# A change to a kernel

A Trainium2 kernel in raw Bass. Each change is traced through the code before it is run; then its result is given, and at the end why.

## The inputs

The reference program's inputs, by name, type and shape:

~~~text
x: float32 [16, 64, 256]
ctx_768: float32 [16, 1024, 192]
L0_xattn_Wq: float32 [256, 256]
L0_xattn_bq: float32 [256]
L0_xattn_Wk: float32 [256, 192]
L0_xattn_bk: float32 [256]
L0_xattn_Wv: float32 [256, 192]
L0_xattn_bv: float32 [256]
L0_attn_w_qkv: float32 [256, 768]
L0_attn_ln_w: float32 [256]
L0_attn_w_proj: float32 [256, 256]
L0_ffn_gate_w: float32 [8, 256]
L0_ffn_w1: float32 [8, 256, 704]
L0_ffn_w2: float32 [8, 704, 256]
L0_ffn_w3: float32 [8, 256, 704]
L0_ffn_sw1: float32 [256, 384]
L0_ffn_sw2: float32 [384, 256]
L0_ffn_sw3: float32 [256, 384]
L1_xattn_Wq: float32 [256, 256]
L1_xattn_bq: float32 [256]
L1_xattn_Wkv: float32 [512, 192]
L1_xattn_bkv: float32 [512]
L1_xattn_Wo: float32 [256, 256]
L1_xattn_bo: float32 [256]
L1_attn_attention_mask: int32 [4, 512]
L1_attn_ln_attn_g: float32 [256]
L1_attn_ln_attn_b: float32 [256]
L1_attn_Wq: float32 [256, 256]
L1_attn_bq: float32 [256]
L1_attn_Wk: float32 [256, 256]
L1_attn_bk: float32 [256]
L1_attn_Wv: float32 [256, 256]
L1_attn_bv: float32 [256]
L1_attn_ln_conv_g: float32 [256]
L1_attn_ln_conv_b: float32 [256]
L1_attn_conv_w: float32 [256, 64, 4]
L1_attn_conv_b: float32 [256]
L1_attn_ln_boom_g: float32 [256]
L1_attn_ln_boom_b: float32 [256]
L1_attn_Wb: float32 [1024, 256]
L1_attn_bb: float32 [1024]
L1_attn_Wu: float32 [256, 1024]
L1_attn_bu: float32 [256]
L1_ffn_router_W: float32 [256, 8]
L1_ffn_router_b: float32 [8]
L1_ffn_W1: float32 [8, 256, 1024]
L1_ffn_b1: float32 [8, 1024]
L1_ffn_W2: float32 [8, 1024, 256]
L1_ffn_b2: float32 [8, 256]
L2_xattn_Wq: float32 [256, 512]
L2_xattn_Wk: float32 [192, 512]
L2_xattn_Wv: float32 [192, 512]
L2_xattn_Wo: float32 [512, 256]
L2_xattn_bo: float32 [256]
L2_attn_theta_log: float32 [128]
L2_attn_nu_log: float32 [128]
L2_attn_gamma_log: float32 [128]
L2_attn_B_re: float32 [128, 256]
L2_attn_B_im: float32 [128, 256]
L2_attn_C_re: float32 [256, 128]
L2_attn_C_im: float32 [256, 128]
L2_attn_D: float32 [256]
L2_ffn_Wg: float32 [256, 8]
L2_ffn_bg: float32 [8]
L2_ffn_W1: float32 [8, 256, 1024]
L2_ffn_W2: float32 [8, 256, 1024]
L2_ffn_W3: float32 [8, 1024, 256]
L3_xattn_Wq: float32 [256, 512]
L3_xattn_Wk: float32 [192, 512]
L3_xattn_Wv: float32 [192, 512]
L3_xattn_Wo: float32 [512, 256]
L3_xattn_bo: float32 [256]
L3_attn_in_proj_w: float32 [256, 1024]
L3_attn_conv_w: float32 [512, 1, 3]
L3_attn_conv_b: float32 [512]
L3_attn_x_proj_w: float32 [512, 544]
L3_attn_dt_proj_w: float32 [512, 512]
L3_attn_dt_proj_b: float32 [512]
L3_attn_out_proj_w: float32 [512, 256]
L3_attn_A_log: float32 [512, 16]
L3_attn_D_param: float32 [512]
L3_ffn_k0: bool [512, 1024]
L3_ffn_k1: bool [1024, 1024]
L3_ffn_k2: bool [1024, 256]
L3_ffn_s0: float32 []
L3_ffn_s1: float32 []
L3_ffn_s2: float32 []
~~~

## The kernel

This version passes the check below. Parts that the changes do not touch are left out, as marked.

~~~python
import concourse.bass as bass
from concourse import mybir
from contextlib import ExitStack
F32 = mybir.dt.float32
F32R = mybir.dt.float32r
U8 = mybir.dt.uint8
I32 = mybir.dt.int32
ALU = mybir.AluOpType
ACT = mybir.ActivationFunctionType
AX = mybir.AxisListType
P = 128
B, S, D = 16, 64, 256
T = B * S
NT = T // P
DC = D // P
SK, CC = 1024, 192
C1 = CC - P
KT = SK // P
HALF = 512
HT = NT // 2
# ... lines 21 to 23 left out
class Chip:
# ... lines 25 to 57 left out
    def load_far(self, sync, loads):
        for to, source in loads:
            sync.dma_start(to, source).then_inc(self.far, 16)
        self.far_loads += len(loads)
    def wait_far(self, eng):
        if self.far_loads:
            eng.wait_ge(self.far, 16 * self.far_loads)
class Stage:
    def __init__(self, chip):
        self.chip, self.nc = chip, chip.nc
# ... lines 68 to 77 left out
    def sbuf(self, *shape, dtype=F32):
        self.chip.names = n = self.chip.names + 1
        return self.stack.enter_context(self.nc.sbuf_tensor(f"buf{n}", list(shape), dtype))
    def psum(self, *shape):
        self.chip.names = n = self.chip.names + 1
        return self.stack.enter_context(self.nc.psum_tensor(f"acc{n}", list(shape), F32))
    def sems(self, n):
        return [self.mine.pop() for _ in range(n)]
# ... lines 86 to 95 left out
    def __init__(self, eng, sem, base=0):
        self.eng, self.sem, self.base, self.n = eng, sem, base, 0
# ... lines 98 to 101 left out
class Statistics:
    def __init__(self, chip, st, src, twice=False, ahead=False):
        self.src, self.twice, self.n, self.ahead = src, twice, chip.norm, ahead
        self.measured, self.rooted = st.sems(2)
        self.raw = st.sbuf(P, NT, 6)
    def tile(self, dve, j):
        n = self.n
        if self.ahead and j == NT - 1:
            return
        dve.bn_stats(self.raw[:, j, :], self.src[:, j, :]).then_inc(self.measured, 1)
        dve.wait_ge(self.measured, 2 * j + 1)
        dve.bn_aggr(n.mv[:, j, :], self.raw[:, j, :]).then_inc(self.measured, 1)
    def close(self, dve):
        if self.ahead:
            return
        n, c = self.n, Chain(dve, self.measured, 2 * NT)
        dve.wait_ge(self.rooted, 1)
        c.link(dve.reciprocal(n.rstd[:, :], n.std[:, :]))
        if self.twice:
            c.link(dve.tensor_tensor(n.var[:, :], n.mv[:, :, 1], n.rstd[:, :], ALU.mult))
            c.link(dve.tensor_tensor(n.var[:, :], n.var[:, :], n.rstd[:, :], ALU.mult))
        c.link(dve.scalar_tensor_tensor(out=n.shift[:, :], in0=n.mv[:, :, 0], scalar=-1.0, in1=n.rstd[:, :],
                                        op0=ALU.mult, op1=ALU.mult))
        if self.twice:
            dve.wait_ge(self.rooted, 2)
            c.link(dve.reciprocal(n.rstd2[:, :], n.std[:, :]))
            c.link(dve.tensor_tensor(n.rstd2[:, :], n.rstd2[:, :], n.rstd[:, :], ALU.mult))
            c.link(dve.scalar_tensor_tensor(out=n.shift2[:, :], in0=n.mv[:, :, 0], scalar=-1.0, in1=n.rstd2[:, :],
                                            op0=ALU.mult, op1=ALU.mult))
    def root(self, act):
        n = self.n
        if self.ahead:
            act.wait_ge(self.measured, 2)
            act.activation(n.std[:, 0:1], n.mv[:, 0, 1:2], ACT.Sqrt, bias=n.eps[:, 0:1])
            return
        act.wait_ge(self.measured, 2 * NT)
        act.activation(n.std[:, :], n.mv[:, :, 1], ACT.Sqrt, bias=n.eps[:, 0:1]).then_inc(self.rooted, 1)
        if self.twice:
            act.wait_ge(self.measured, 2 * NT + 3)
            act.activation(n.std[:, :], n.var[:, :], ACT.Sqrt, bias=n.eps[:, 0:1]).then_inc(self.rooted, 1)
class Ahead:
    def __init__(self, chip, st, statistics, keep, tiles):
        self.chip, self.statistics, self.keep, self.tiles = chip, statistics, keep, tiles
        self.links = 0
        self.rooted, self.inverted, self.normed, self.turned = st.sems(4)
        chip.normed_tiles = tiles
# ... lines 148 to 159 left out
    def root(self, act, j):
        n = self.chip.norm
        act.wait_ge(self.statistics.measured, 2 * j + 2)
        act.activation(n.std[:, j:j + 1], n.mv[:, j, 1:2], ACT.Sqrt, bias=n.eps[:, 0:1]).then_inc(self.rooted, 1)
# ... lines 164 to 179 left out
    def copy(self, act, acc, dst, gain=None):
# ... lines 181 to 186 left out
class FirstHalf:
    def __init__(self, chip, st, statistics, keep, dst, banks):
        self.chip, self.statistics, self.keep, self.dst, self.banks = chip, statistics, keep, dst, banks
        self.scaled, self.by_act, self.by_dve, self.turned = st.sems(4)
        chip.normed_tiles = HT
# ... lines 192 to 211 left out
    def on_scalar(self, act, meanwhile=None):
        n, src = self.chip.norm, self.statistics.src
        def root(x):
            at = slice(2 * x, 2 * x + 2)
            act.wait_ge(self.statistics.measured, 4 * x + 4)
            act.activation(n.std[:, at], n.mv[:, at, 1], ACT.Sqrt, bias=n.eps[:, 0:1]).then_inc(self.statistics.rooted, 1)
# ... lines 218 to 239 left out
        self.chip, self.landed = chip, landed
    def one_tile(self, dve, c, X, j):
        chip, n = self.chip, self.chip.norm
# ... lines 243 to 270 left out
class StepWeights:
    def __init__(self, chip, sb, w):
        C = 4
        self.x_part, self.dt = sb(P, C, HALF), sb(P, C, HALF)
        self.loads = [(self.x_part[:, :, :], w["L3_attn_x_proj_wT"]), (self.dt[:, :, :], w["L3_attn_dt_proj_w"])]
        self.filled, self.copied, self.kept = chip.step_filled, chip.step_copied, chip.step_kept
    def products(self, pe, banks, units):
        C = 4
# ... lines 279 to 291 left out
class FirstKeys:
    UNITS = 6
# ... lines 294 to 338 left out
def idle_products(chip, pe, acc, n):
    for _ in range(n):
        pe.matmul(acc[:, 0:D], chip.ident[:, :], chip.zeros[:, :], start=True, stop=True)
# ... lines 342 to 347 left out
        self.first, self.both, self.dve_copied, self.act_copied = first, both, dve_copied, act_copied
# ... lines 349 to 357 left out
def normed_jobs(chip, src, keep, dst, ident, jobs, loads=(), gain=None, twice=False, sets=(), setup=None, early=None,
# ... lines 359 to 362 left out
    first, chip.normed_tiles = chip.normed_tiles, 0
    late, chip.late = chip.late, None
# ... lines 365 to 367 left out
        by_scalar, by_vector, both, nbanks = LATE_BY_SCALAR, LATE_BY_VECTOR, True, nbanks + DC
    elif first:
        by_scalar, by_vector = (), tuple(range(first, NT))
    with Stage(chip) as st:
# ... lines 372 to 377 left out
        statistics = Statistics(chip, st, stats, ahead=ahead is not None) if stats is not None else None
# ... lines 379 to 395 left out
        work = own(st, turned, banks, features, act_steps, statistics, next_norm) if own is not None else {}
# ... lines 397 to 405 left out
        def source(c, h):
            acc = turned[c][h][:, :]
# ... lines 408 to 547 left out
def matmul_jobs(chip, jobs, loads, setup=None, nbanks=6, then=None, stats=None, twice=False, ahead=(), also=None, first=None,
                between=None):
# ... lines 550 to 559 left out
        statistics = Statistics(chip, st, stats, twice=twice) if stats is not None else None
# ... lines 561 to 631 left out
def copy_out(dst):
    def write(eng, acc):
        return eng.copy(dst, acc) if is_scalar_engine(eng) else eng.tensor_copy(dst, acc)
# ... lines 635 to 637 left out
def halves(h):
    return slice(h * HALF, (h + 1) * HALF)
# ... lines 640 to 644 left out
        self.chip = chip
# ... lines 646 to 654 left out
        chip, par = self.chip, self.par
# ... lines 656 to 700 left out
def lru(chip, X, xn, xnT, ident, w, front, ahead):
# ... lines 702 to 704 left out
    with ExitStack() as es:
# ... lines 706 to 716 left out
        def recurrence(st, turned, banks, features, act_steps, statistics, next_norm):
            driven, steps, turned_back, read_out, added = st.sems(5)
# ... lines 719 to 797 left out
def buffers(chip, es):
    def sb(*shape, dtype=F32):
        chip.names = n = chip.names + 1
        return es.enter_context(chip.nc.sbuf_tensor(f"buf{n}", list(shape), dtype))
    return sb
def tile(j):
    return slice(j * P, (j + 1) * P)
# ... lines 805 to 807 left out
def binary_mlp(chip, X, xn, xnT, ident, w, front, ahead):
# ... lines 809 to 811 left out
    with ExitStack() as es:
# ... lines 813 to 926 left out
        work = {}
# ... lines 928 to 941 left out
def conv_pool_mlp(chip, X, xn, xnT, ident, w, front, ahead):
# ... lines 943 to 946 left out
    with ExitStack() as es:
# ... lines 948 to 953 left out
        with ExitStack() as inner:
# ... lines 955 to 961 left out
            def convolved(st, turned, banks, features, act_steps, statistics, next_norm):
                biased, filled, summed = st.sems(3)
# ... lines 964 to 993 left out
        def pooled(st, turned, banks, features, act_steps, statistics, next_norm):
# ... lines 995 to 998 left out
            projected, evicted, queries_pooled, keyed, keys_pooled, valued, added = st.sems(7)
# ... lines 1000 to 1081 left out
        work = {}
        normed_jobs(chip, H, xn, aT, ident, [], gain=gains[:, 1], stats=H, ahead=xn, own=pooled,
                    then={"act": lambda act, done: work["act"](act)})
        g = sb(P, FC, T)
        jobs = []
        for h in range(2):
            for m in range(FC):
                def write(eng, acc, m=m, h=h):
                    return eng.activation(g[:, m, halves(h)], acc, ACT.Gelu, bias=bb[:, m:m + 1])
# ... lines 1091 to 1094 left out
        normed_jobs(chip, H, xn, aT, ident, jobs, gain=gains[:, 2], rest_at=2, own=add_bias)
        jobs = []
        for j in range(NT):
            def write(eng, acc, j=j):
                if j == 0:
                    eng.wait_ge(chip.last_bias_added, 1)
                eng.tensor_tensor(X[:, j, :], X[:, j, :], H[:, j, :], ALU.add).then_inc(chip.folded, 1)
                eng.wait_ge(chip.folded, j + 1)
                return eng.tensor_tensor(X[:, j, :], X[:, j, :], acc, ALU.add)
            jobs.append(([(g[:, k, tile(j)], Wu[:, k, :]) for k in range(FC)], (P, D), "dve", write))
        matmul_jobs(chip, jobs, [], stats=X, ahead=ahead)
E = 8
def peeled(eng, n, first=1, last=0):
# ... lines 1108 to 1114 left out
def gate_products(chip, X, xn, xnT, ident, gate, gate_bias, logits, loads):
    jobs = []
    for j in range(NT):
        def write(eng, acc, j=j):
            if gate_bias is None:
                return eng.tensor_copy(logits[:, j, :], acc)
            return eng.tensor_tensor(logits[:, j, :], acc, gate_bias, ALU.add)
        jobs.append((j // 4, [(xnT[:, k, tile(j)], gate[:, k, :]) for k in range(DC)], (P, E), "dve", write))
    normed_jobs(chip, X, xn, xnT, ident, jobs, loads=loads, both=True, then={"dve": lambda dve, done: chip.wait_far(dve)})
# ... lines 1124 to 1128 left out
        self.both = self.all_by_expert[:, :, :].rearrange("p e j -> p j e")
# ... lines 1130 to 1197 left out
def routed_experts(chip, X, xn, xnT, ident, logits, K, tables, width, gated, loads_of, ahead, shared=None, step=None, first_kv=None):
# ... lines 1199 to 1205 left out
    with ExitStack() as es:
# ... lines 1207 to 1239 left out
        with Stage(chip) as st:
# ... lines 1241 to 1259 left out
            steps, ranked, numbered, placed, tabled, shifted, exp_done = st.sems(7)
# ... lines 1261 to 1585 left out
SHARED = 384
def shared_and_routed_front(chip, w):
    gate, s1, s3, s2 = front_views(chip, (DC, E), (DC, SHARED), (DC, SHARED), (SHARED // P, D))
    return (gate, s1, s3, s2), [(gate[:, :, :], w["gate_w"]), (s1[:, :, :], w["sw1"]), (s3[:, :, :], w["sw3"]),
                                (s2[:, :, :], w["sw2"])]
def shared_and_routed(chip, X, xn, xnT, ident, w, front, ahead):
    HID = 704
    gate, s1, s3, s2 = front
# ... lines 1594 to 1607 left out
        routed_experts(chip, X, xn, xnT, ident, logits, 2, tables, HID, True, loads_of, ahead, (s1, s3, s2, hid_s), first_kv=chip.first_kv)
def top1_experts_front(chip, w):
    gate, gb = front_views(chip, (DC, E), (E,))
    return (gate, gb), [(gate[:, :, :], w["router_W"]), (gb, w["router_b"].rearrange("o e -> (o e)").partition_broadcast(P))]
def top1_experts(chip, X, xn, xnT, ident, w, front, ahead):
    gate, gb = front
# ... lines 1614 to 1624 left out
        routed_experts(chip, X, xn, xnT, ident, logits, 1, tables, 1024, False, loads_of, ahead, step=chip.step_parts)
def capacity_experts_front(chip, w):
    gate, gb = front_views(chip, (DC, E), (E,))
# ... lines 1628 to 1631 left out
        self.chip, self.w = chip, w
# ... lines 1633 to 1639 left out
def capacity_experts(chip, X, xn, xnT, ident, w, front, ahead):
# ... lines 1641 to 1648 left out
    with ExitStack() as es:
        sb = buffers(chip, es)
        gate, gb = front
# ... lines 1652 to 1913 left out
def one_head_xattn(chip, X, xn, xnT, ident, w, front, ahead):
    nc = chip.nc
    PAIRS, RING = NT, 4
    with ExitStack() as es:
# ... lines 1918 to 1942 left out
        jobs = []
        for h in range(2):
            for n, dst in enumerate((q0, q1)):
                def write(eng, acc, n=n, to=dst[:, halves(h)]):
                    if is_scalar_engine(eng):
                        return eng.activation(to, acc, ACT.Identity, bias=weights.bias[:, n:n + 1])
                    return eng.tensor_scalar(to, acc, weights.bias[:, n:n + 1], None, ALU.add)
# ... lines 1950 to 1960 left out
        with Stage(chip) as st:
# ... lines 1962 to 1970 left out
            acc_y = st.psum(P, HALF)
# ... lines 1972 to 1989 left out
            def _(pe):
# ... lines 1991 to 2037 left out
                for i in range(PAIRS + 3):
                    if i < PAIRS:
                        scores(i)
                    if i == PAIRS + 2:
                        pe.wait_ge(exp_done, PAIRS - 1)
# ... lines 2043 to 2058 left out
            def _(act):
                chip.phases.sines(act)
                def exponent(p):
# ... lines 2062 to 2064 left out
                    act.activation(probs[p % 2][:, :], acc_s[p % 2][:, :], ACT.Exp, bias=shift[:, p:p + 1],
                                   accum_out=total[:, p:p + 1]).then_inc(exp_done, 1)
# ... lines 2067 to 2081 left out
            def _(dve):
                def largest(p):
# ... lines 2084 to 2087 left out
                    dve.scalar_tensor_tensor(out=shift[:, v], in0=negmax[:, v], scalar=of_bias[:, v], in1=of_bias[:, v],
                                             op0=ALU.subtract, op1=ALU.add).then_inc(shift_ready, 1)
# ... lines 2090 to 2102 left out
                def add(p):
                    dve.wait_ge(y_filled, p + 1)
                    dve.tensor_tensor(X[:, p, :], X[:, p, :], acc_y[:, 0:D], ALU.add).then_inc(added, 1)
                    dve.wait_ge(added, p + 1)
                    statistics.tile(dve, p)
                dve.memset(m1[C1:C1 + 1, :], 1.0).then_inc(ones_ready, 1)
                for i in range(PAIRS + 3):
# ... lines 2110 to 2115 left out
                    if 2 <= i <= PAIRS + 1:
                        dve.wait_ge(exp_done, i - 1)
# ... lines 2118 to 2121 left out
        self.chip = chip
# ... lines 2123 to 2155 left out
def load_tokens(chip, X, ident, w, load_first, load_later, weights):
    with Stage(chip) as st:
        spread, filled, phases_in = st.sems(3)
        acc_whole, acc_rest = st.psum(P, DC, 2 * P), st.psum(P, HALF)
        acc_row, acc_bias = acc_rest[:, 0:D], acc_rest[:, D:D + DC + 1]
        zeroed, eps_set, ident_in = st.sems(3)
        x_in = st.sems(4)
        spare = st.psum(P, HALF)
        statistics = Statistics(chip, st, X)
# ... lines 2165 to 2207 left out
def attend_eight(chip, X, xn, xnT, q0, q1, Wv0, Wv1, Wo, bias, first, w, ident, ahead):
# ... lines 2209 to 2213 left out
    with Stage(chip) as st:
# ... lines 2215 to 2225 left out
        acc_y = acc_v[:, 0:2, :].rearrange("p i t -> p (i t)")
        spare = acc_v.rearrange("p i t -> p (i t)")
        keys_in, ctx_in = st.sems(2), st.sems(2)
        (scored, part_most, most_ready, most_turned, top_ready, top_spread, spread_copied, shifted, exp_done, adding,
         partial_ready, summed, inverse_ready, mixed, mixed_copied, values_filled, values_ready, y_filled, added,
         biased, ones_ready) = st.sems(21)
        statistics = Statistics(chip, st, X, ahead=True)
# ... lines 2233 to 2254 left out
        def _(pool):
# ... lines 2256 to 2258 left out
            for p in range(PAIRS):
                t = probsT[p % 2]
                for n in range(2):
                    pool.wait_ge(exp_done, 2 * p + n + 1)
# ... lines 2263 to 2267 left out
                if p >= 2:
                    pool.wait_ge(summed, p - 1)
# ... lines 2270 to 2276 left out
        def _(pe):
# ... lines 2278 to 2307 left out
            def mix_wide(p, following):
# ... lines 2309 to 2315 left out
                for n in range(KT):
                    if n % 4 == 0:
                        pe.wait_ge(exp_done, 2 * p + n // 4 + 1)
# ... lines 2319 to 2331 left out
            def add_up(p):
# ... lines 2333 to 2343 left out
                ins.then_inc(summed, 1)
            def project_values(g):
                pe.wait_ge(mixed_copied, 4 * g + 4)
                if g:
                    pe.wait_ge(added, g)
# ... lines 2349 to 2356 left out
            def project_out(g):
                pe.wait_ge(values_ready, g + 1)
                for i in range(HEADS // 2):
                    ins = pe.matmul(acc_y, values[:, i, :], Wo[:, i, :], start=(i == 0), stop=(i == HEADS // 2 - 1))
                ins.then_inc(y_filled, 1)
# ... lines 2362 to 2387 left out
        def _(act):
# ... lines 2389 to 2393 left out
            def exponent(p, n):
                t = probsT[p % 2][:, 4 * n:4 * n + 4, :]
                act.wait_ge(shifted, 2 * p + n + 1)
                act.activation(t, t, ACT.Exp).then_inc(exp_done, 1)
# ... lines 2398 to 2420 left out
        def _(dve):
# ... lines 2422 to 2439 left out
            def invert(g, x):
                at = slice(x * S, x * S + S)
                dve.wait_ge(summed, 4 * g + 2 * x + 2)
# ... lines 2443 to 2447 left out
            def add(g):
# ... lines 2449 to 2451 left out
                dve.tensor_tensor(X[:, g, :], X[:, g, :], acc_y, ALU.add).then_inc(added, 1)
                dve.wait_ge(added, g + 1)
# ... lines 2454 to 2470 left out
def eight_head_xattn(chip, X, xn, xnT, ident, w, Wq, ahead):
    HEADS, DH = 8, 64
    INNER = HEADS * DH
    MC = INNER // P
    with ExitStack() as es:
        sb = buffers(chip, es)
        q0, q1 = sb(P, B, HEADS, S), sb(P, B, HEADS, S)
        Wv0, Wv1, Wo, bias = sb(P, MC, P), sb(P, MC, P), sb(P, MC, D), sb(P, D)
# ... lines 2479 to 2486 left out
        with ExitStack() as inner:
# ... lines 2488 to 2490 left out
            for h in range(2):
                for m in range(MC):
                    def write(eng, acc, m=m, h=h):
                        dst = qT[:, m, halves(h)]
                        if is_scalar_engine(eng):
                            return eng.activation(dst, acc, ACT.Copy, scale=DH ** -0.5)
                        return eng.tensor_scalar(dst, acc, DH ** -0.5, None, ALU.mult)
# ... lines 2498 to 2500 left out
            for i in range(MC):
                for t, qd in enumerate((q0, q1)):
                    for h in range(2):
                        for e in range(2):
                            at = slice(e * DH, e * DH + DH)
                            def write(eng, acc, qd=qd, n=2 * i + e, h=h):
                                dst = qd[:, 8 * h:8 * h + 8, n, :]
                                src = acc.rearrange("p (b s) -> p b s", s=S)
                                return eng.copy(dst, src) if is_scalar_engine(eng) else eng.tensor_copy(dst, src)
# ... lines 2510 to 2520 left out
def sixteen_head_xattn(chip, X, xn, xnT, ident, w, front, ahead):
    nc = chip.nc
    HEADS, DH = 16, 16
# ... lines 2524 to 2526 left out
    UNITS = 4
    HT = KT // 2
    with ExitStack() as es:
# ... lines 2530 to 2534 left out
        Wo, bias, bv = sb(P, DC, D), sb(P, D), sb(P, DC)
# ... lines 2536 to 2545 left out
        jobs = []
        for h in range(2):
            for m in range(DC):
                def write(eng, acc, m=m, h=h):
                    src = acc.rearrange("p (b s) -> p b s", s=S)
                    for t in range(2):
                        dst = a[:, 8 * h:8 * h + 8, m, t, :]
                        if is_scalar_engine(eng):
                            ins = eng.activation(dst, src, ACT.Identity, bias=shift[:, m, t:t + 1], scale=side[:, t:t + 1])
                        else:
                            ins = eng.tensor_scalar(dst, src, bq[:, m:m + 1], side[:, t:t + 1], ALU.add, ALU.mult)
                    return ins
# ... lines 2558 to 2563 left out
        with Stage(chip) as st:
# ... lines 2565 to 2578 left out
            acc_o, acc_scale, acc_y = acc_oy[:, 0:2 * P], acc_oy[:, 2 * P:4 * P], acc_oy[:, 2 * P:4 * P]
            ctx_in = st.sems(2)
            (scored, max_ready, exp_done, turned, copied_by_dve, copied_by_act, mixed, low_ready, gap_ready, factor_ready,
             part_ready, whole_ready, inverse_ready, weight_ready, spread_ready, spread_turned, scale_ready, scaled_ready,
             both_ready, mixed_ready, y_filled, added, kv_filled, kv_ready, biased) = st.sems(25)
# ... lines 2584 to 2601 left out
            def _(pool):
# ... lines 2603 to 2606 left out
                for q in range(QUADS):
                    x = q % 2
                    pool.wait_ge(low_ready, q + 1)
                    pool.tensor_tensor(gap[:, :, :], per_half(low), negmax[:, x, :, :], ALU.subtract).then_inc(gap_ready, 1)
# ... lines 2611 to 2625 left out
            def _(pe):
                def bank_free(n):
                    if n % 2 == 0:
                        pe.wait_ge(exp_done, UNITS * (after_first(n) // 2) + 1)
# ... lines 2630 to 2650 left out
                def scores(s):
# ... lines 2652 to 2656 left out
                    for i in range(UNITS):
                        if s:
                            pe.wait_ge(exp_done, UNITS * (s - 1) + i + 1)
# ... lines 2660 to 2663 left out
                def turn(s, i):
                    pe.wait_ge(exp_done, UNITS * s + i + 1)
# ... lines 2666 to 2674 left out
                def mix(s):
# ... lines 2676 to 2682 left out
                    if s >= 9 and s % 8 == 1:
                        pe.wait_ge(added, s // 8)
# ... lines 2685 to 2722 left out
            def _(act):
                def project_out(n):
                    b, j = n // 2 // PER_BATCH, n // 2 % PER_BATCH
                    act.wait_ge(kv_filled, after_first(n + 1))
                    if n % 2:
                        if j == 0 and b >= 2:
                            act.wait_ge(scored, UNITS * PER_BATCH * (b - 1))
                        act.activation(kT[b % 2][:, j // 2, halves(j % 2)], bank(n), ACT.Identity,
                                       bias=bk[:, j // 2:j // 2 + 1]).then_inc(kv_ready, 1)
                    else:
                        if j == 0 and b >= 3:
                            act.wait_ge(mixed, PER_BATCH * (b - 2))
                        act.copy(v[b % 3][:, 2 * j:2 * j + 2, :], bank(n).rearrange("p (k d) -> p k d", k=2)
                                 ).then_inc(kv_ready, 1)
                def exponent(s, i):
                    x, h = s // 2 % 2, s % 2
                    act.wait_ge(max_ready, UNITS * s + i + 1)
                    if s >= 2:
                        act.wait_ge(turned, UNITS * (s - 2) + i + 1)
                    act.activation(probs[s % 2][:, i, :], acc_s[i][:, :], ACT.Exp, bias=negmax[:, x, h, i:i + 1],
                                   accum_out=total[:, x, h, i:i + 1]).then_inc(exp_done, 1)
# ... lines 2744 to 2748 left out
                def keep_last(s):
                    act.wait_ge(turned, UNITS * s + 4)
# ... lines 2751 to 2753 left out
                for s in range(STEPS + 1):
                    if s < STEPS:
                        for i in range(UNITS):
# ... lines 2757 to 2759 left out
                    if s < MORE:
                        project_out(kv.UNITS + 2 * s)
                        project_out(kv.UNITS + 2 * s + 1)
                    if s:
                        keep_last(s - 1)
                statistics.root(act)
            @block.vector
            def _(dve):
                def largest(s, i):
                    dve.wait_ge(scored, UNITS * s + i + 1)
                    dve.tensor_reduce(negmax[:, s // 2 % 2, s % 2, i:i + 1], acc_s[i][:, :], AX.X, ALU.max, negate=True
                                      ).then_inc(max_ready, 1)
                def lowest(q):
                    x = q % 2
                    dve.wait_ge(max_ready, 2 * UNITS * (q + 1))
# ... lines 2775 to 2777 left out
                def keep(s, i):
                    dve.wait_ge(turned, UNITS * s + i + 1)
# ... lines 2780 to 2799 left out
                def add(g):
# ... lines 2801 to 2803 left out
                    dve.tensor_tensor(X[:, g, :], X[:, g, :], acc_y, ALU.add).then_inc(added, 1)
                    dve.wait_ge(added, g + 1)
                    statistics.tile(dve, g)
                for s in range(STEPS + 3):
                    if s < STEPS:
                        for i in range(UNITS):
# ... lines 2810 to 2823 left out
                statistics.close(dve)
# ... lines 2825 to 2827 left out
def selective_scan(chip, X, xn, xnT, ident, w, front, ahead):
    nc = chip.nc
    CH, NS = 512, 16
    C = CH // P
    with ExitStack() as es:
        sb = buffers(chip, es)
        u, gate, delta = (sb(P, C, T) for _ in range(3))
        brows = sb(P, NT, NS)
        Win, cw, cb = front
        A, Dp, dtb = sb(P, NS, C), sb(P, C), sb(P, C)
        Wo = sb(P, C, D)
# ... lines 2839 to 2841 left out
        Wx, Wdt = (buffers(chip, early)(P, C, n) for n in (2 * NS, CH))
        rows_dram = nc.dram_tensor("state_rows", [NS, T], F32, kind="Internal").ap()
        with ExitStack() as inner:
            ib = buffers(chip, inner)
            up = ib(P, C, B, S + 2)
            jobs = []
            for m0, h in ((0, 0), (0, 1), (C, 0), (C, 1)):
                for m in range(m0, m0 + C):
                    def write(eng, acc, m=m, h=h):
                        if m < C:
                            return eng.tensor_copy(up[:, m, 8 * h:8 * h + 8, 1:S + 1],
                                                   acc.rearrange("p (b s) -> p b s", s=S))
                        return eng.activation(gate[:, m - C, halves(h)], acc, ACT.Silu)
                    jobs.append((h, [(Win[:, k, tile(m)], xnT[:, k, halves(h)]) for k in range(DC)], (P, HALF),
                                 "dve" if m < C else "act", write))
            def convolve(dve, done):
                c = Chain(dve, done["steps"])
                c.link(dve.engine_nop())
                for m in range(C):
# ... lines 2861 to 2865 left out
            def activate(m):
                def work(act, done):
                    act.wait_ge(done["steps"], 3 * m + 4)
                    act.activation(u[:, m, :], delta[:, m, :], ACT.Silu)
                return work
            def activate_last(act, done):
                activate(C - 1)(act, done)
                chip.wait_far(act)
            normed_jobs(chip, X, xn, xnT, ident, jobs,
                        loads=[(A[:, :, :], w["A_log"]), (Dp[:, :], w["D_param"]), (dtb[:, :], w["dt_proj_b"]),
                               (Wx[:, :, :], w["x_rows_w"]), (Wdt[:, :, :], chip.step_weights), (Wo[:, :, :], w["out_proj_w"])],
# ... lines 2877 to 2879 left out
        with ExitStack() as inner:
            ib = buffers(chip, inner)
            bc = ib(2 * NS, T)
            du = ib(P, C, T)
            e, p = ([ib(P, 2, HALF) for _ in range(2)] for _ in range(2))
            with Stage(chip) as st:
# ... lines 2886 to 2889 left out
                (projected, rows_kept, filled, magnitude, exp_done, links, raised, log_done, du_ready, turned, copied,
                 last_copied, rows_turned, rows_ready, rates_ready, kept) = st.sems(16)
# ... lines 2892 to 2898 left out
                def _(sync):
                    st.clear_other_set(sync)
                    sync.wait_ge(rows_kept, 2)
                    sync.dma_start(rows_dram, bc[NS:2 * NS, :]).then_inc(kept, 16)
                    sync.wait_ge(kept, 16)
                @block.tensor
                def _(pe):
                    def project(h):
                        for k in range(C):
                            ins = pe.matmul(acc_x[h][0:2 * NS, :], Wx[:, k, :], u[:, k, halves(h)],
                                            start=(k == 0), stop=(k == C - 1))
                        ins.then_inc(projected, 1)
                    def step(h):
                        for m in range(C):
                            n = h * C + m
                            if n >= 3:
                                pe.wait_ge(exp_done, n - 2)
                            for k in range(C):
                                ins = pe.matmul(acc_z[n % 3][:, :], Wdt[:, k, tile(m)], u[:, k, halves(h)],
                                                start=(k == 0), stop=(k == C - 1))
# ... lines 2919 to 2940 left out
                    pe.wait_ge(exp_done, 2 * C)
                    idle_products(chip, pe, acc_z[0], 10)
# ... lines 2943 to 2945 left out
                def _(act):
                    def keep_rows(h):
                        act.wait_ge(projected, h + 1)
                        act.copy(bc[:, halves(h)], acc_x[h][0:2 * NS, :]).then_inc(rows_kept, 1)
                    def exponents(h):
                        for m in range(C):
                            n, em = h * C + m, e[m // 2][:, m % 2, :]
# ... lines 2953 to 2958 left out
                            act.activation(em, em, ACT.Exp, scale=-1.0).then_inc(exp_done, 1)
# ... lines 2960 to 2991 left out
                def _(dve):
# ... lines 2993 to 2996 left out
                    def raise_by_one(q):
                        em, pm, z, _, _ = part(q)
                        dve.wait_ge(exp_done, q // 2 * C + q % 2 * 2 + 2)
                        chain.link(dve.tensor_scalar(pm, em, 1.0, None, ALU.add))
                        dve.sem_inc(raised, 1)
                        chain.link(dve.scalar_tensor_tensor(out=em, in0=pm, scalar=-1.0, in1=em, op0=ALU.add,
                                                            op1=ALU.subtract))
                        chain.link(dve.scalar_tensor_tensor(out=z, in0=z, scalar=0.0, in1=em, op0=ALU.max, op1=ALU.subtract))
                    def finish(q):
                        em, pm, z, up, dup = part(q)
                        dve.wait_ge(log_done, q + 1)
                        chain.link(dve.tensor_tensor(z, z, dup, ALU.add))
                        dve.tensor_tensor(dup, z, up, ALU.mult).then_inc(du_ready, 1)
                    for h in range(2):
                        for q in (2 * h, 2 * h + 1):
                            raise_by_one(q)
                        for q in (2 * h, 2 * h + 1):
                            finish(q)
                        if h == 0:
                            for x in range(2):
                                dve.memset(decay[x][:, :, 0:1], 0.0)
                            dve.wait_ge(rows_ready, 1)
                            for j in range(NT):
                                dve.tensor_scalar(diag[0][:, j, :], ident[:, :], brows[:, j, 0:1], None, ALU.mult)
                    dve.wait_ge(turned, 4)
                    dve.tensor_copy(turned_to(3), acc_turn[1][:, :, :, :]).then_inc(last_copied, 1)
        early.close()
        ROUNDS, UNITS = C // 2 * NS, C * NS
        with Stage(chip) as st:
            crow = [st.sbuf(P, T) for _ in range(2)]
            QUADS, STATES = UNITS // 4, 8
# ... lines 3028 to 3035 stand in the diff
            def _(sync):
                st.clear_other_set(sync)
                for m in range(ROUNDS):
                    if m >= 2 and m % 2 == 0:
                        sync.wait_ge(read_by_pool, m)
                    elif m >= 2:
# ... lines 3042 to 3047 stand in the diff
                    m, c = n // 2, chunk(n)
                    if m:
                        pe.wait_ge(diag_ready, m)
                    if n >= 2:
                        pe.wait_ge(scanned, n - 1)
                    for j in range(NT):
                        ins = pe.matmul(acc_d[n % 2][:, tile(j)], xn[:, j, tile(c)] if c < DC else xnT[:, c - DC, tile(j)],
                                        diag[m % 2][:, j, :], start=True, stop=True)
                    ins.then_inc(driven, 1)
                def add_up(n):
                    q, y = n // 4, n % 2
                    if n % (2 * NS) < 2 and n >= 2 * NS:
                        pe.wait_ge(kept, y + 1)
                    for h in range(2):
                        ins = pe.matmul(acc_y[y][:, halves(h)], ident[:, :], state[n % STATES][:, halves(h)],
                                        start=(q % (NS // 2) == 0), stop=(q == NS // 2 - 1 or n >= UNITS - 2))
                    ins.then_inc(summed, 1)
                for n in range(UNITS):
                    drive(n)
                    if n >= 5 and n % 4 in (1, 2):
                        first = n - 5
                        pe.wait_ge(paired, first // 4 * 2 + first % 4 + 1)
                        add_up(first)
                for n in range(UNITS - 4, UNITS):
                    if n < UNITS - 2:
                        pe.wait_ge(read_by_pool, 2 * QUADS - 2 + n % 4 + 1)
# ... lines 3074 to 3079 stand in the diff
                    if m >= 2:
                        act.wait_ge(driven, 2 * m - 2)
                    for j in range(NT):
                        ins = act.activation(diag[m % 2][:, j, :], ident[:, :], ACT.Copy, scale=brows[:, j, m % NS:m % NS + 1])
                    ins.then_inc(diag_ready, 1)
                def decays(n):
                    c, s = chunk(n), n // 2 % NS
                    if n >= 2:
                        act.wait_ge(scanned, n - 1)
                    act.activation(decay[n % 2][:, :, 1:S], delta[:, c, :].rearrange("p (b s) -> p b s", s=S)[:, :, 1:S],
                                   ACT.Exp, scale=A[:, s, c:c + 1]).then_inc(exp_done, 1)
                for m in range(ROUNDS):
                    for y in range(2):
                        if m:
# ... lines 3094 to 3099 stand in the diff
                    if n >= 2:
                        dve.wait_ge(exp_done, n - 1)
                    dve.wait_ge(driven, n + 1)
                    p = n - STATES
                    if p >= 0 and p % 4 < 2:
                        dve.wait_ge(summed, p // 4 * 2 + p % 4 + 1)
                    elif p >= 0:
                        dve.wait_ge(paired, p // 4 * 2 + p % 4 - 1)
                    dve.tensor_tensor_scan(state[n % STATES][:, :], decay[n % 2][:, :, :].rearrange("p b s -> p (b s)"),
                                           acc_d[n % 2][:, :], 0.0, ALU.mult, ALU.add).then_inc(scanned, 1)
                def read_out(n):
                    m = n // 2
                    dve.wait_ge(rows_in[1], m // 2 * 16 + 16)
                    dve.wait_ge(scanned, n + 1)
                    dve.tensor_tensor(state[n % STATES][:, :], state[n % STATES][:, :], crow[1][:, :], ALU.mult
                                      ).then_inc(read_by_dve, 1)
                def keep(c, sums):
                    dve.wait_ge(summed, sums)
                    dve.scalar_tensor_tensor(out=u[:, c, :], in0=u[:, c, :], scalar=Dp[:, c:c + 1], in1=acc_y[c % 2][:, :],
                                             op0=ALU.mult, op1=ALU.add).then_inc(kept, 1)
                for n in range(UNITS):
                    scan(n)
                    if n % 4 >= 2:
                        read_out(n)
                    if n in (2 * NS + 1, 2 * NS + 2):
                        keep(n - 2 * NS - 1, NS + n - 2 * NS - 2)
# ... lines 3126 to 3133 stand in the diff
                    pool.wait_ge(kept, c + 1)
                    pool.tensor_tensor(u[:, c, :], u[:, c, :], gate[:, c, :], ALU.mult).then_inc(gated, 1)
                for q in range(QUADS):
                    for y in range(2):
                        now = state[(4 * q + y) % STATES]
                        pool.wait_ge(rows_in[0], q * 16 + 16)
                        pool.wait_ge(scanned, 4 * q + y + 1)
                        pool.tensor_tensor(now[:, :], now[:, :], crow[0][:, :], ALU.mult).then_inc(read_by_pool, 1)
                    if q < QUADS - 1:
                        for y in range(2):
                            now, other = state[(4 * q + y) % STATES], state[(4 * q + 2 + y) % STATES]
                            pool.wait_ge(read_by_pool, 2 * q + y + 1)
                            pool.wait_ge(read_by_dve, 2 * q + y + 1)
                            pool.tensor_tensor(now[:, :], now[:, :], other[:, :], ALU.add).then_inc(paired, 1)
# ... lines 3148 to 3166 stand in the diff
def local_attention(chip, X, xn, xnT, ident, w, W, ahead):
    nc = chip.nc
    DH = 16
    GROUPS = NT
    with ExitStack() as es:
        sb = buffers(chip, es)
        a, kT, v = sb(P, B, DC, 2, 2, S), sb(P, DC, T), sb(P, B, 8, 2 * DH)
        Wp, side, lnw, mask = sb(P, 4, D), sb(P, DC, 4), sb(P, DC), sb(P, 4)
        twice, causal = sb(P, P, dtype=F32R), sb(P, 8, S, dtype=F32R)
        late = []
        with ExitStack() as inner:
            ib = buffers(chip, inner)
            qk = [ib(P, NT, D) for _ in range(2)]
            twice_in, causal_in = ib(P, P), ib(P, 8, S)
            raw, mv, ms, std = ib(P, 2 * NT, 6), ib(P, 2 * NT, 2), ib(P, 2 * NT), ib(P, 2 * NT)
            jobs = []
            for h in range(2):
                for j in range(4 * h, 4 * h + 4):
                    for n in range(2):
                        jobs.append((h, [(xnT[:, k, tile(j)], W[:, k, n * D:(n + 1) * D]) for k in range(DC)], (P, D),
                                     "act", copy_out(qk[n][:, j, :])))
            for b in range(B):
                for n in range(2):
                    c0 = 2 * D + n * P
                    jobs.append((1, [(xnT[:, k, b * S:(b + 1) * S], W[:, k, c0:c0 + P]) for k in range(DC)],
                                 (slice(n * S, n * S + S), P), ("act", "dve")[b // 4 % 2],
                                 lambda eng, acc, b=b, n=n: copy_out(v[n * S:n * S + S, b, :, 0:DH])(
                                     eng, acc.rearrange("p (h d) -> p h d", d=DH))))
            def statistics_of(n):
                def stats(dve, done):
# ... lines 3197 to 3200 left out
                return stats
# ... lines 3202 to 3221 left out
            def root(act, done):
                act.wait_ge(done["steps"], 4 * NT + 2)
                act.activation(std[:, :], ms[:, :], ACT.Sqrt).then_inc(done["act_steps"], 1)
# ... lines 3225 to 3228 left out
            normed_jobs(chip, X, xn, xnT, ident, jobs,
                        loads=[(Wp[:, :, :], w["w_proj"]), (mask[:, :], w["side"]), (lnw[:, :], w["ln_w"]),
                               (twice_in[:, :], w["twice"]), (causal_in[:, :, :], w["causal"])],
                        sets=[(v[:, :, :, DH:2 * DH], 0.0)], own=one_pass_mask, rest_at=3, at={"dve": {2 * NT + 8: scales}, "act": {2 * NT + 16: root}},
                        then={"act": scale_keys})
            for c in range(DC):
                chip.names += 1
                late.append(es.enter_context(nc.psum_tensor(f"acc{chip.names}", [P, HALF], F32)))
# ... lines 3237 to 3277 left out
        with Stage(chip) as st:
# ... lines 3279 to 3285 left out
            acc_y = st.psum(P, HALF)
            spare = acc_s[0].rearrange("p y i s -> p (y i s)")
            (scored, max_ready, shifted, exp_done, summed, inverted, normed, turned, turned_copied, mixed, mixed_copied,
             y_filled, added, late_kept) = st.sems(14)
            statistics = Statistics(chip, st, X)
# ... lines 3291 to 3294 left out
            def _(sync):
# ... lines 3296 to 3307 left out
                chip.load_far(sync, ahead)
                chip.wait_far(sync)
            @block.tensor
            def _(pe):
# ... lines 3312 to 3357 left out
                def output(g):
                    pe.wait_ge(mixed_copied, g + 1)
                    if g:
                        pe.wait_ge(added, g)
                    for i in range(4):
                        ins = pe.matmul(acc_y[:, 0:D], mT[g % 2][:, i, :], Wp[:, i, :], start=(i == 0), stop=(i == 3))
# ... lines 3364 to 3375 left out
                idle_products(chip, pe, spare, 4)
            @block.scalar
            def _(act):
                def exponent(g):
                    act.wait_ge(shifted, g + 1)
                    act.activation(blocks(probs[g % 3]), blocks(probs[g % 3]), ACT.Exp).then_inc(exp_done, 1)
# ... lines 3382 to 3409 left out
                statistics.root(act)
            @block.vector
            def _(dve):
                def shift(g):
# ... lines 3414 to 3420 left out
                    dve.tensor_tensor(t, s, m[:, :].unsqueeze(2).broadcast_to([P, 16, S]), ALU.subtract
                                      ).then_inc(shifted, 1)
                def normalise(g):
                    t, n = blocks(probs[g % 3]), total[g % 2]
                    dve.wait_ge(exp_done, g + 1)
                    dve.tensor_reduce(n[:, :], t, AX.X, ALU.add).then_inc(summed, 1)
                    dve.wait_ge(summed, g + 1)
# ... lines 3428 to 3430 left out
                def add(g):
                    dve.wait_ge(y_filled, g + 1)
                    dve.tensor_tensor(X[:, g, :], X[:, g, :], acc_y[:, 0:D], ALU.add).then_inc(added, 1)
                    dve.wait_ge(added, g + 1)
# ... lines 3435 to 3442 left out
                statistics.close(dve)
def program(nc, w, out, stages):
    chip = Chip(nc)
    with ExitStack() as es:
        X = es.enter_context(nc.sbuf_tensor("x_tokens", [P, NT, D], F32))
# ... lines 3448 to 3451 left out
        chip.sent_rows = nc.dram_tensor("rows_sent", [TILES * P, D], F32, kind="Internal").ap()
        chip.done_rows = nc.dram_tensor("rows_done", [TILES * P, D], F32, kind="Internal").ap()
        slots = E * int(T / E * 1.25)
        chip.slots_sent = nc.dram_tensor("slots_sent", [slots + E * T, D], F32, kind="Internal").ap()
        chip.slots_done = nc.dram_tensor("slots_done", [slots + 1, D], F32, kind="Internal").ap()
        chip.slots_early = nc.dram_tensor("slots_early", [slots - slots // E + 1, D], F32, kind="Internal").ap()
        chip.sent, chip.done = (r.rearrange("(n p) d -> n p d", p=P) for r in (chip.sent_rows, chip.done_rows))
        chip.norm = Norm(buffers(chip, es))
        chip.late_rows = es.enter_context(nc.sbuf_tensor("late_rows", [P, HT, D], F32))
        chip.row_int = es.enter_context(nc.sbuf_tensor("row_int", [P, 2, NT], I32))
        chip.late_scale = es.enter_context(nc.sbuf_tensor("late_scale", [P, HT], F32))
        chip.phases = Phases(chip, buffers(chip, es), w)
        chip.front = es.enter_context(nc.sbuf_tensor("first_weights", [P, FRONT], F32))
# ... lines 3465 to 3468 left out
        chip.first_loads = fronts[0][1]
        chip.ident = ident
        chip.out = out
        chip.step_weights = nc.dram_tensor("step_weights", [P, 4, HALF], F32, kind="Internal").ap()
        for n, s in enumerate(stages):
# ... lines 3474 to 3484 left out
            if s == "L3_attn":
                chip.signs = es.enter_context(nc.sbuf_tensor("first_signs", [P, DC, 1024], F32R))
# ... lines 3487 to 3634 left out
~~~

## The check

Each version is built for the chip and then run in the instruction-level simulator with its race detector on. The run must end, and the outputs must be finite and agree with the reference within bounds. A version can fail by a data race, a semaphore race, a deadlock, NaN or inf, wrong values, a read of memory that it has not written, or a refusal by the build. The simulator fills memory that was never written with NaN and refuses most reads of bytes that still belong to an earlier tile.

## Change 1, to the kernel above

~~~diff
--- before.py
+++ after.py
@@ -3028,8 +3028,12 @@
             state = [st.sbuf(P, T) for _ in range(STATES)]
             acc_d, acc_y = ([st.psum(P, T) for _ in range(2)] for _ in range(2))
             rows_in = st.sems(2)
-            (diag_ready, exp_done, driven, scanned, read_by_pool, read_by_dve, paired, summed, kept, gated) = st.sems(10)
+            (diag_ready, exp_done, driven, scanned, read_by_pool, read_by_dve, paired, summed, kept, gated, last_gated, projected,
+             added) = st.sems(13)
+            statistics = Statistics(chip, st, X)
             block = st.block()
+            def out(j):
+                return acc_d[j // HT][:, j % HT * D:j % HT * D + D]
             def chunk(n):
                 return n // (2 * NS) * 2 + n % 2
             @block.sync
@@ -3042,6 +3046,9 @@
                         sync.wait_ge(read_by_dve, m - 1)
                     sync.dma_start(crow[m % 2][:, :], rows_dram[m % NS:m % NS + 1, :].broadcast_to([P, T])
                                    ).then_inc(rows_in[m % 2], 16)
+                    if m == 2:
+                        chip.load_far(sync, ahead)
+                chip.wait_far(sync)
             @block.tensor
             def _(pe):
                 def drive(n):
@@ -3074,6 +3081,22 @@
                     else:
                         pe.wait_ge(read_by_dve, 2 * QUADS - 2 + n % 4 - 1)
                     add_up(n)
+                def project_out(j, c):
+                    return pe.matmul(out(j), u[:, c, tile(j)], Wo[:, c, :], start=(c == 0 and j % 2 == 0), stop=(c == C - 1 and j % 2 == 1))
+                for j in range(NT):
+                    if j % HT == 0:
+                        pe.wait_ge(scanned, UNITS - 1 + j // HT)
+                    for c in range(2):
+                        if j == 0:
+                            pe.wait_ge(gated, c + 1)
+                        project_out(j, c)
+                pe.wait_ge(gated, C - 1)
+                pe.wait_ge(last_gated, 1)
+                for j in range(NT):
+                    for c in range(2, C):
+                        ins = project_out(j, c)
+                    ins.then_inc(projected, 1)
+                idle_products(chip, pe, acc_y[0], 4)
             @block.scalar
             def _(act):
                 def diagonals(m):
@@ -3094,6 +3117,7 @@
                             decays(2 * m + y)
                     if m + 1 < ROUNDS:
                         diagonals(m + 1)
+                statistics.root(act)
             @block.vector
             def _(dve):
                 def scan(n):
@@ -3126,8 +3150,18 @@
                 for c in range(2, C):
                     keep(c, 2 * QUADS + c - 1)
                 dve.wait_ge(kept, C)
-                dve.tensor_tensor(u[:, C - 1, :], u[:, C - 1, :], gate[:, C - 1, :], ALU.mult)
-                dve.wait_ge(gated, C - 1)
+                dve.tensor_tensor(u[:, C - 1, :], u[:, C - 1, :], gate[:, C - 1, :], ALU.mult).then_inc(last_gated, 1)
+                k0 = ahead[0][0].bitcast(U8)
+                chip.wait_far(dve)
+                for j in range(NT):
+                    dve.wait_ge(projected, j + 1)
+                    dve.tensor_tensor(X[:, j, :], X[:, j, :], out(j), ALU.add).then_inc(added, 1)
+                    dve.wait_ge(added, j + 1)
+                    statistics.tile(dve, j)
+                    if 1 <= j <= 4:
+                        k, h = (j - 1) % DC, (j - 1) // DC
+                        dve.tensor_tensor(chip.signs[:, k, halves(h)], k0[:, k, halves(h)], k0[:, DC + k, halves(h)], ALU.subtract)
+                statistics.close(dve)
             @block.gpsimd
             def _(pool):
                 def gates(c):
@@ -3148,19 +3182,6 @@
                     if q in (QUADS // 2 + 1, QUADS // 2 + 2):
                         gates(q - QUADS // 2 - 1)
                 gates(2)
-        jobs = []
-        for j in range(NT):
-            def write(eng, acc, j=j):
-                return eng.tensor_tensor(X[:, j, :], X[:, j, :], acc, ALU.add)
-            jobs.append(([(u[:, k, tile(j)], Wo[:, k, :]) for k in range(C)], (P, D), "dve", write))
-        def first_signs(k, h):
-            def work(dve):
-                k0 = ahead[0][0].bitcast(U8)
-                chip.wait_far(dve)
-                dve.tensor_tensor(chip.signs[:, k, halves(h)], k0[:, k, halves(h)], k0[:, DC + k, halves(h)], ALU.subtract)
-            return work
-        matmul_jobs(chip, jobs, [], stats=X, ahead=ahead,
-                    between={1 + n: first_signs(n % DC, n // DC) for n in range(4)})
 def local_attention_front(chip, w):
     (W,) = front_views(chip, (DC, 3 * D))
     return W, [(W[:, :, :], w["w_qkv"])]
~~~

### Trace

1. The hunks, in order.
- Stage setup: three more semaphores (`last_gated`, `projected`, `added`), a `Statistics` on `X` (two semaphores and a [P, 8, 6] buffer), and `out(j)`, a 256-column view into `acc_d[j // 4]`.
- Sync: `load_far(sync, ahead)` after the row DMA of m = 2, and `wait_far(sync)` at the end.
- PE: `project_out` over c = 0, 1, then over c = 2, 3, into `acc_d`; four idle products into `acc_y[0]`.
- ACT: `statistics.root(act)`.
- DVE: `last_gated` replaces the wait on `gated`; then adds into `X`, `bn_stats`/`bn_aggr`, four sign subtractions and `close`.
- Removed: the later `matmul_jobs` stage with the same products, loads, signs and statistics.

2. Space and semaphores. `raw` takes 8·6·4 = 192 bytes per partition, which is small. The stage draws 13 + 2 + 2 = 17 semaphores from `st.sems`. The passing sixteen-head stage draws 25 + 2 and then a `Statistics`, which makes at least 29 with its two. PSUM does not grow: `acc_d` and `acc_y` are four [P, 1024] fp32 tensors of 4 KiB, so two banks each and eight in all. This closes.

3. Bank map of `out(j)`. Each j covers 256 fp32 = 1 KiB, half a 2 KiB bank. `out(0)` and `out(1)` share the first bank of `acc_d[0]`; `out(2)` and `out(3)` share its second. `out(4)`, `out(5)` and `out(6)`, `out(7)` share the two banks of `acc_d[1]` in the same way. All 128 partitions are used, so each pair also shares all four quadrants.

4. Do the start flags lose a partial sum? `start=(c == 0 and j % 2 == 0)`. For j=0, c=0 clears the bank's bits and writes columns 0:256, and c=1 adds. For j=1, c=0 has no start and finds the bits of 256:512 clear, so it overwrites; c=1 adds. In the second pass c=2 and c=3 add in both halves. By the Trainium skill's PSUM page, a start on only the first matmul of the bank with disjoint columns is one of the two working idioms. At j=6 and j=7 the pattern is the same. The sums are right.

5. Can the first projection overwrite drive data that a scan still reads? UNITS = 4·16 = 64. At j=0 PE waits `scanned` >= 63, so scan 62, the last reader of `acc_d[0]`, is complete. At j=4 it waits for 64, so scan 63 has released `acc_d[1]`. PE issued `drive(62)` and `drive(63)` earlier, and those scans waited `driven` 63 and 64. This closes.

6. Who writes the `u` chunks before they are multiplied? For j=0, PE waits `gated` 1 before c=0 and 2 before c=1; the pool increments them in `gates(0)` and `gates(1)`. The second pass waits `gated` >= C-1 = 3, for the pool's `gates(2)`, and `last_gated` >= 1, attached to the DVE multiply of chunk 3. That multiply follows `dve.wait_ge(kept, C)`. All four reads are ordered.

7. Is there a cycle? PE finishes its last `add_up` before projecting. DVE's last `keep` needs `summed` = 2·16 + 3 - 1 = 34. With 64 units there are two sums per quad, 32 in all from n % 4 in (0, 1), plus the two of n = 62, 63, so 34. `gates(2)` needs `kept` 3, which does not depend on the projection. DVE then waits on `projected`, and PE already has all it needs. No wait closes a cycle.

8. Far loads. The sync body adds `len(ahead)` to `far_loads` before the DVE body is written, so `chip.wait_far(dve)` includes these DMAs. It waits for the full total of 16 each, which the skill's DMA page gives as the point where all data has landed. The old front weights `Win`, `cw` and `cb` have no printed reader in this stage. The sign reads therefore follow the loads. The exact addresses of `ahead` lie in left-out lines, so no fault is claimed there.

9. Idle products write `acc_y[0][:, 0:256]`. Its last reader is `keep(2)`. DVE's `kept` wait comes before the increment of `last_gated`, on which PE waited. This closes, and `acc_y` shares no bank with `acc_d`.

10. Statistics. For j=0, the addition raises `added` to 1, DVE waits for it, then `bn_stats` raises `measured` to 1 and `bn_aggr` to 2. After j=7 it is 16. `root` waits for 16 and increments `rooted`; `close` waits for that before its reciprocal. `X` is thus not read while the add is still in the pipeline. The sign subtractions have operands on the same partitions and write their own `signs` halves.

11. Now the second projection pass against the DVE reads. PE runs, for each j, `for c in range(2, C): ins = project_out(j, c)` and `ins.then_inc(projected, 1)`. DVE runs `dve.wait_ge(projected, j + 1)` and reads `out(j)`. The question is whether PE may still be writing that bank.

For j=0, the c=3 matmul raises `projected` to 1. DVE may now read columns 0:256 of bank 0. PE has no wait before j=1, and at once issues c=2 and c=3 into columns 256:512 of that bank. Nothing orders the DVE read against those two writes: `projected` 1 does not cover them, and PE never waits on `added` here.

12. Other trips. `projected` = 3 releases the read of `out(2)` while j=3 writes the same bank. Values 5 and 7 do the same for `out(4)` and `out(6)`. Odd j is safe: `projected` = 2 means both halves of bank 0 are complete, and the following PE writes go to the next bank.

Does the in-order completion of matmuls help? It guarantees that j=0's matmuls are complete at `projected` = 1, but says nothing about j=1's later ones. `wait_far` might delay DVE, but its DMAs were issued near m=2 and do not order PE's second pass before the read.

13. Do disjoint columns excuse the overlap? The skill's PSUM page says that a TensorE write and a VectorE access to one bank and quadrant collide even at disjoint columns, and asks for semaphore guards by bank and quadrant. The read and the writes here share all four quadrants. Step 4's flags protect the accumulation but give no synchronisation with the reader. The `stop` at odd j also shows that the bank stays open until j=1, c=3, after the first read is released; the page allows only a synchronised read in mid-group.

14. Weighing. The certain structural fault is the unordered pair of step 11: DVE reading `out(0)` against PE writing `out(1)` in one bank, repeated at j=2, 4 and 6. Values would otherwise come out right, and no deadlock or unwritten read was found. The remaining doubt is whether the detector judges this pair by bank or only by address. The forecast is a PSUM bank conflict, met first at j=0.

Verdict before the run: it fails with a data race (chance of passing: 27 in 100).

### Result

The version failed with a data race.

~~~text
PsumBankConflict: PSUM bank conflict (core 0): DVE READ(acc596) and the earlier PE WRITE(acc596) both use PSUM bank 0, partitions 0-31, and nothing orders them: the earlier instruction is PE instruction #9883 and engine DVE is only synchronized with PE instructions through #9882.
Prior Instruction I-23531 :  PE Matmult out=[dt.float32@acc596_set+256:[[1024, 128], [1, 256]]] in=[dt.float32@buf558_set+512:[[1024, 128], [1, 256]], dt.float32@buf551_set+2176:[[4096, 128], [1, 128]]] start_tensor_calc=False stop_tensor_calc=False tile_size=(128, 128) tile_position=(0, 0) 
Current Instruction I-24311 : DVE TensorTensor wait:S[stage_1_22]>=1 out=[dt.float32@x_tokens_set:[[2048, 128], [1, 256]]] in=[dt.float32@x_tokens_set:[[2048, 128], [1, 256]], dt.float32@acc596_set:[[1024, 128], [1, 256]]] op=AluOpType.add  update:S[stage_1_21]++1
~~~

## Trying a fix

Step 11 found this fault: DVE's add reads `acc596` columns 0:256 after `projected` 1, synchronized only through PE #9882, while #9883 writes `acc596`+256, the j = 1, c = 2 product. The wait must cover both products of a bank, also at step 12's j = 2, 4, 6.

~~~diff
--- before.py
+++ after.py
@@ -3155,5 +3155,5 @@
                 chip.wait_far(dve)
                 for j in range(NT):
-                    dve.wait_ge(projected, j + 1)
+                    dve.wait_ge(projected, j // 2 * 2 + 2)
                     dve.tensor_tensor(X[:, j, :], X[:, j, :], out(j), ALU.add).then_inc(added, 1)
                     dve.wait_ge(added, j + 1)
~~~

The waits become 2, 2, 4, 4, 6, 6, 8, 8, so each bank has received its last PE write before DVE reads either half. PE raises `projected` to 8 without waiting on these reads, so no cycle arises, and its later increments follow the counted ones in order. No space or semaphore is added. A fault hidden behind the first, such as one in the far loads or the split start and stop flags, remains possible but less likely. Chance of passing: 86 in 100.

The patched version passed the check.

The run confirms that waits of 2, 2, 4, 4, 6, 6, 8, 8 leave no fault that the check finds, split start and stop flags included; the patched version was not run on a chip. The patch cures the fault and adds no order that a shared bank does not need. It gives up the overlap of each even tile's read with the odd tile's products, which was the fault.

## Why change 1 failed

Two engines that touch one PSUM bank and quadrant need an order between them, whatever columns they use. The message reports such a pair, and step 13 gives the rule. The fault is real on a chip too: where the read and the writes overlap in time, it raises PSUM_COLLISION and the reader mostly gets wrong data. Before the change `matmul_jobs` ran these products, with `nbanks=6`; how it assigns banks is left out.

The trace in hindsight. The forecast was right, and by the true cause. Step 11 decided it, on the bank map of step 3. The sums recount: 17 semaphores, 34 sums (30 in the loop, 4 after), `measured` 16. The first result settles the doubt of step 14: the detector judges by bank and partitions, since the two column ranges are disjoint. The pairs at j=2, 4 and 6 in step 12 follow from the same code but were not run to a report; the patched version orders them as well. Step 8 left the addresses of `ahead` to left-out lines; the patched version keeps those loads and sign reads in that order and passed.

To carry over. When a change packs two matmul results into the same bank and quadrants of PSUM and drains each on its own semaphore count, check every matmul that writes the other half: it must be ordered against the first read, as in the patched version, where the count releasing that read covers it. Start flags and disjoint columns do not order the reader.
